# A change to a kernel

A Trainium2 kernel in raw Bass. Each change is traced through the code before it is run; then its result is given, and at the end why.

## The inputs

From the reference program:

~~~python
kernel_name = 'mk_gnn_ffn_d1_gnn_r8_c108a9'
~~~

The reference program's inputs, by name, type and shape:

~~~text
x: float32 [6250, 256]
src: int32 [206250]
dst: int32 [206250]
L0_gnn_W_heads: float32 [8, 64, 256]
L0_gnn_b_heads: float32 [8, 64]
L0_gnn_a_heads: float32 [8, 128]
L0_gnn_g_heads: float32 [8, 64]
L0_gnn_beta_heads: float32 [8, 64]
L0_gnn_W_out: float32 [256, 512]
L0_gnn_b_out: float32 [256]
L0_gnn_a_out: float32 [512]
L0_gnn_g_out: float32 [256]
L0_gnn_beta_out: float32 [256]
L0_ffn_router_w: float32 [8, 256]
L0_ffn_w1: float32 [8, 256, 256]
L0_ffn_b1: float32 [8, 256]
L0_ffn_w2: float32 [8, 256, 256]
L0_ffn_b2: float32 [8, 256]
~~~

## The kernel

This version passes the check below. Parts that the changes do not touch are left out, as marked.

~~~python
import concourse.bass as bass
from concourse import mybir
from contextlib import ExitStack
FP32 = mybir.dt.float32
BF16 = mybir.dt.bfloat16
FP16 = mybir.dt.float16
I32 = mybir.dt.int32
U16 = mybir.dt.uint16
U32 = mybir.dt.uint32
ALU = mybir.AluOpType
ACT = mybir.ActivationFunctionType
AX = mybir.AxisListType
P = 128
NODES = 6250
FEAT = 256
HEADS = 8
HDIM = 64
HD = HEADS * HDIM
# ... lines 19 to 23 left out
BLOCKS = NODES // NB
CHUNK_BLOCKS = 10
CHUNKS = BLOCKS // CHUNK_BLOCKS
assert CHUNKS * CHUNK_BLOCKS == BLOCKS and CHUNK_BLOCKS % 2 == 0 and BLOCKS % 2 == 0 and BLOCKS <= 64
EP = max(p for p in range(1, P + 1) if EDGES % p == 0)
# ... lines 29 to 31 left out
PARTS = 6
PCOLS = ECOLS // PARTS
assert PARTS * PCOLS == ECOLS
PART_TILES = (EP * PCOLS + 2 * (P - 1) * BLOCKS) // P
GROUP = 4
HALVES = 2
MOST_TILES = (EDGES + P * BLOCKS) // P
LANE_GROUPS = 2
STEPS = -(-MOST_TILES // (GROUP * LANE_GROUPS)) * GROUP * LANE_GROUPS
COLS = -(-STEPS // P) * P
GROUPS = STEPS // GROUP
LANE_RING = 2
LANE_CHUNKS = GROUPS // LANE_GROUPS
assert LANE_CHUNKS * LANE_GROUPS == GROUPS
PIECES = 3
DST_LOW = 1024
MAGIC = 1.5 * 2.0 ** 23
# ... lines 49 to 56 stand in the diff
assert LANE_CHUNKS % LANE_RING == 0
EXP_SET = "natural_log_exp_and_others"
ROW1 = HD + HEADS
ROW2 = FEAT + 4
class Chain:
    def __init__(self, eng, sem, base=0):
        self.eng, self.sem, self.base, self.n = eng, sem, base, 0
    def mark(self, ins):
        ins.then_inc(self.sem, 1)
        self.n += 1
    def wait(self):
        self.eng.wait_ge(self.sem, self.base + self.n)
def column(ap, width):
    return ap.unsqueeze(2).to_broadcast([ap.shape[0], ap.shape[1], width])
def middle(ap, count):
    return ap.unsqueeze(1).to_broadcast([ap.shape[0], count, ap.shape[1]])
# ... lines 73 to 83 left out
class Stage:
    def __init__(self, nc, ctx, sems, name):
        self.nc, self.ctx, self.sems, self.name = nc, ctx, sems, name
    def sb(self, name, shape, dt=FP32):
        return self.ctx.enter_context(self.nc.sbuf_tensor(f"{self.name}_{name}", shape, dt))
    def ps(self, name, shape, dt=FP32):
        return self.ctx.enter_context(self.nc.psum_tensor(f"{self.name}_{name}", shape, dt))
    def sem(self, name):
        return self.sems.enter_context(self.nc.semaphore(f"{self.name}_{name}"))
    def block(self):
        return self.ctx.enter_context(self.nc.Block())
def constants(nc, ctx, sems):
    st = Stage(nc, ctx, sems, "const")
    k = {
        "ident": st.sb("ident", [P, P]),
        "iota": st.sb("iota", [P, P]),
# ... lines 100 to 102 left out
    zeroed, counted = st.sem("zeroed"), st.sem("counted")
    with ExitStack() as inner:
        block = inner.enter_context(nc.Block())
        @block.gpsimd
        def _(pool):
            nc.gpsimd.memset(k["ident"][:, :], 0.0).then_inc(zeroed, 1)
# ... lines 109 to 113 left out
            pool.wait_ge(zeroed, 1)
            nc.gpsimd.affine_select(out=k["ident"][:, :], in_=k["ident"][:, :], compare_op=ALU.not_equal,
                                    fill=1.0, base=0, pattern=[[-1, P]], channel_multiplier=1).then_inc(counted, 1)
    return k
def project_heads(nc, ctx, sems, k, x, w_heads, b_heads, a_heads, table1, s_src1, banks, spare):
    st = Stage(nc, ctx, sems, "proj")
    KF, OUT = FEAT // P, 2 * HEADS
    ROWS = 3
# ... lines 122 to 124 left out
    mean, apart, within = (st.sb(n, [NB, CHUNK_BLOCKS]) for n in ("mean", "apart", "within"))
    scale, bias = (st.sb(n, [NB, 2, CHUNK_BLOCKS]) for n in ("scale", "bias"))
# ... lines 127 to 135 left out
    rows = st.sb("rows", [P, ROWS, ROW1])
# ... lines 137 to 140 left out
    s = {n: st.sem(n) for n in names.split()}
    stored, x_loaded = [st.sem(f"stored{n}") for n in range(ROWS)], [st.sem(f"x_loaded{n}") for n in range(2)]
    def begins(b):
        return 60 + 18 * b
    def sync():
        sp = nc.sync
        yield 0
        def load(c):
            chunk = x[c * CHUNK_BLOCKS * NB:(c + 1) * CHUNK_BLOCKS * NB, :].rearrange("(b p) f -> p b f", p=NB)
            for at in (slice(0, EVEN), slice(EVEN, NB)):
                sp.dma_start(x_raw[at, c % 2, :, :], chunk[at, :, :]).then_inc(x_loaded[c % 2], 16)
        load(0)
        load(1)
        for b in range(BLOCKS):
# ... lines 155 to 160 left out
            for at in (slice(0, EVEN), slice(EVEN, NB)):
                sp.dma_start(table1[b * NB + at.start:b * NB + at.stop, :], rows[at, b % ROWS, :]).then_inc(stored[b % ROWS], 16)
        for n in range(ROWS):
            sp.wait_ge(stored[n], 32 * len(range(n, BLOCKS, ROWS)))
    def gpsimd():
# ... lines 166 to 172 left out
        for b in range(BLOCKS):
            yield begins(b) + 28
            pool.wait_ge(s["rows_kept"], b + 1)
            here = rows[0:NB, b % ROWS, :]
# ... lines 177 to 180 left out
        dve, seq = nc.vector, Chain(nc.vector, s["vec"])
# ... lines 182 to 204 left out
    def scalar():
# ... lines 206 to 215 left out
        for odd in range(PER_COLUMN):
            at = slice(odd * HDIM, (odd + 1) * HDIM)
# ... lines 218 to 239 left out
        for when, (what, n) in sorted(steps(), key=lambda one: one[0]):
# ... lines 241 to 244 left out
            elif what == "normal":
                c, at = n // CHUNK_BLOCKS, n % CHUNK_BLOCKS
# ... lines 247 to 249 left out
                act.activation(normed[0:NB, n % 2, :], x_raw[0:NB, c % 2, at, :], ACT.Identity, bias=bias[:, c % 2, at:at + 1],
                               scale=scale[:, c % 2, at:at + 1]).then_inc(s["is_normed"], 1)
# ... lines 252 to 317 left out
def sort_edges(nc, sems, k, src, dst, node_of, local_of, step_info, first_row, lane_rows, projection):
    with ExitStack() as ctx:
        st = Stage(nc, ctx, sems, "sort")
# ... lines 321 to 326 left out
        place = st.sb("place", [EP, PARTS, 2, PCOLS])
# ... lines 328 to 334 left out
        before = st.sb("before", [P, P])
# ... lines 336 to 380 left out
        def scaled_before(n):
            return n // SLOTS * len(SCALED) + sum(at < n % SLOTS for at in SCALED)
# ... lines 383 to 391 left out
        assert TURNS_OUT < SWEEPS and TB <= 4
        step_of = st.sb("step_of", [P, PARTS * TB])
        QUARTER = COLS // 4
        def later(row, rows, dt):
            at = member_all[:, row * 2 * COLS:(row + rows) * 2 * COLS]
            return at.bitcast(dt).rearrange("p (r s) -> p r s", r=rows)
        goes_to = later(0, 2, FP32)
        route = member_all[:, 0:2 * COLS].bitcast(FP16).rearrange("p (u s) -> p u s", u=2)
# ... lines 400 to 406 stand in the diff
        turn_i, before_i = part_i[0:1, 0:STEPS], part2_i[0:1, 0:STEPS]
        names = ("src_loaded dst_loaded zeroed shaped vec is_member counted totals_out placed_start ranked rank_used prefixed "
                 "numbered lane_made scaled slot_made slot_used swept packed_made packed_turned turn_out reach_made step_made "
                 "step_known route_made route_used block_known row_ready laid_out dst_used cast lane_known is_keyed is_spread is_compared picked "
                 "local_made local_turned lane_kept lanes_stored")
        s = {n: st.sem(n) for n in names.split()}
        ps_a, ps_b = st.ps("ps_a", [P, 2, 512]), st.ps("ps_b", [P, 2, 512])
        ps_c, ps_d = st.ps("ps_c", [P, 2, 512]), st.ps("ps_d", [P, 2, 512])
# ... lines 415 to 417 left out
        block = st.block()
        @block.sync
        def _(sp):
            for to, edge_ends, there in ((src_i, src, s["src_loaded"]), (dst_i, dst, s["dst_loaded"])):
                by_row = edge_ends.rearrange("(p t) -> p t", p=EP)
                for at in (slice(0, EVEN), slice(EVEN, EP)):
                    sp.dma_start(to[at, :], by_row[at, :]).then_inc(there, 16)
# ... lines 425 to 429 left out
        def _(pool):
# ... lines 431 to 433 left out
            nc.gpsimd.memset(before[:, :], 1.0).then_inc(s["zeroed"], 1)
            nc.gpsimd.memset(one_column[:, :], 0.0).then_inc(s["zeroed"], 1)
            nc.gpsimd.memset(one_each[:, :], 1.0).then_inc(s["zeroed"], 1)
            nc.gpsimd.memset(far[:, :], 0.0).then_inc(s["zeroed"], 1)
# ... lines 438 to 445 left out
            pool.wait_ge(s["zeroed"], 4)
            nc.gpsimd.affine_select(out=before[:, :], in_=before[:, :], compare_op=ALU.is_gt, fill=0.0, base=0,
                                    pattern=[[1, P]], channel_multiplier=-1)
            nc.gpsimd.affine_select(out=step_back[:, :], in_=k["ident"][:, :], compare_op=ALU.not_equal, fill=-1.0,
                                    base=-1, pattern=[[1, P]], channel_multiplier=-1)
            nc.gpsimd.affine_select(out=one_column[:, :], in_=one_column[:, :], compare_op=ALU.not_equal, fill=1.0,
                                    base=-P, pattern=[[1, 2 * P]], channel_multiplier=0)
            nc.gpsimd.affine_select(out=one_each[:, :], in_=one_each[:, :], compare_op=ALU.is_gt, fill=0.0,
                                    base=BLOCKS, pattern=[[0, 1]], channel_multiplier=-1)
            nc.gpsimd.affine_select(out=far[:, :], in_=far[:, :], compare_op=ALU.not_equal, fill=NOWHERE,
                                    base=-BLOCKS, pattern=[[0, 1]], channel_multiplier=1).then_inc(s["shaped"], 1)
# ... lines 457 to 472 left out
        def _(dve):
# ... lines 474 to 483 left out
            def take_targets():
                dve.wait_ge(s["dst_loaded"], 32)
                seq.mark(nc.vector.tensor_scalar(scratch_i[:, :], dst_i[:, :], 10, None, ALU.logical_shift_right))
                nc.vector.tensor_scalar(src_i[:, :], dst_i[:, :], DST_LOW - 1, None, ALU.bitwise_and).then_inc(s["dst_used"], 1)
# ... lines 488 to 583 left out
            nc.vector.tensor_scalar(at_rank[:, :], k["iota"][:, 0:BLOCKS], rank_of[:, :], None, ALU.is_equal).then_inc(s["is_compared"], 1)
# ... lines 585 to 623 left out
            blocks = block_row[:, 1:STEPS + 1]
            last, here = flags[:, 0, 0:STEPS], flags[:, 1, 0:STEPS]
            def by_group(row):
                return row.rearrange("p (g j) -> p g j", j=GROUP)
            def numbers_of(row):
# ... lines 629 to 634 stand in the diff
                yield
                seq.mark(nc.vector.tensor_tensor(last, blocks, block_row[:, 2:STEPS + 2], ALU.not_equal))
                yield
                seq.mark(nc.vector.tensor_copy(turn_i, blocks))
                yield
                seq.wait()
                seq.mark(nc.vector.scalar_tensor_tensor(before_i, blocks, -1.0, last, ALU.add, ALU.add))
# ... lines 642 to 649 stand in the diff
                spread = here.rearrange("p (g a b) -> p g a b", a=GROUP // NOWHERES, b=NOWHERES)
                place = numbers_of(32)[:, :, 1, :].rearrange("p g (a b) -> p g a b", b=NOWHERES)
                seq.mark(nc.vector.tensor_tensor(spread, blocks.rearrange("p (g a b) -> p g a b", a=GROUP // NOWHERES, b=NOWHERES),
                                                 nowhere, ALU.subtract))
                yield
                seq.wait()
                seq.mark(bank_of(numbers_of(64)[:, :, 1, :], turn_i))
                yield
                seq.mark(nc.vector.tensor_tensor(here, here, last, ALU.mult))
# ... lines 659 to 664 stand in the diff
                w = min(P, PART_TILES - n % TB * P)
                if n >= 2:
                    dve.wait_ge(s["route_used"], n - 1)
                nc.vector.tensor_scalar(route[0:w, n % 2, :], count_all_h[0:w, :], step_of[0:w, n:n + 1], None,
                                        ALU.is_equal).then_inc(s["route_made"], 1)
# ... lines 670 to 674 left out
            for _ in numbers_of_banks:
                pass
            for half, ps in enumerate((ps_a, ps_b)):
                seq.mark(nc.vector.tensor_scalar(final_i[:, 2 * half * QUARTER:2 * (half + 1) * QUARTER].rearrange("p (q t) -> p q t", q=2),
                                                 ps[:, :, 0:QUARTER], 16.0, k["iota_p"][:, :], ALU.mult, ALU.max))
# ... lines 680 to 694 left out
        def _(act):
# ... lines 696 to 700 left out
            nc.scalar.activation(row_of[:, :, :], column(row_at[:, :], P), ACT.Copy).then_inc(s["row_ready"], 1)
            for part in range(PARTS):
                extra.upto(keyed_at(part, BLOCKS - 1))
                act.wait_ge(s["numbered"], part + 1)
                nc.scalar.activation(total[:, :], ps_d[:, 0, 0:PCOLS], ACT.Copy).then_inc(s["totals_out"], 1)
# ... lines 706 to 708 left out
            for q in range(4):
                of_step = (ps_c, ps_d)[q // 2][:, q % 2, 0:QUARTER]
                at, n = q * QUARTER, min(QUARTER, STEPS - q * QUARTER)
                nc.scalar.activation(step_info[0:1, at:at + n], of_step[32:33, 0:n], ACT.Copy)
                nc.scalar.activation(block_row[:, 1 + at:1 + at + n], of_step[0:1, 0:n], ACT.Copy, bias=-1.0).then_inc(s["block_known"], 1)
            def scale_columns(part, first, last):
                for n in range(part * PCOLS + first * COLUMNS, part * PCOLS + last * COLUMNS):
                    slot, value_at = n % SLOTS, slice(n, n + 1)
                    if slot in SCALED:
# ... lines 718 to 721 left out
                        nc.scalar.activation(by_lane[:, slot, 1, :], plain_lane[:, made % LANES_AHEAD, :], ACT.Copy,
                                             scale=high[:, value_at]).then_inc(s["scaled"], 1)
            def take_sums(part):
# ... lines 725 to 728 left out
                nc.scalar.activation(packed[:, 1, :], ps_b[:, part % 2, 0:PART_TILES], ACT.Copy, scale=64.0).then_inc(s["packed_made"], 1)
            def take_turned(part):
                act.wait_ge(s["packed_turned"], (part + 1) * TB)
                for t in range(TB):
                    w = min(P, PART_TILES - t * P)
                    nc.scalar.activation(packed_t[0:w, part, t, :, :], ps_c[0:w, t // 2, t % 2 * 2 * P:(t % 2 + 1) * 2 * P]
                                         .rearrange("p (n l) -> p n l", l=P), ACT.Copy).then_inc(s["turn_out"], 1)
# ... lines 736 to 750 left out
        def _(pe):
# ... lines 752 to 756 left out
            for part in range(PARTS):
# ... lines 758 to 768 left out
                if kept["scored"]:
                    pe.wait_ge(kept["rows"], kept["scored"])
# ... lines 771 to 792 left out
            pe.wait_ge(kept["rows"], BLOCKS)
# ... lines 794 to 838 left out
            for part in range(PARTS):
# ... lines 840 to 850 left out
                for ps in both_numbers:
                    ins = nc.tensor.matmul(ps, zeros_h[:, 0:P], zeros_h[:, :], start=False, stop=True)
# ... lines 853 to 861 left out
                                               route[0:w, n % 2, q * QUARTER:(q + 1) * QUARTER],
                                               start=n == number == 0, stop=n == PARTS * TB - 1 and number == 1)
                ins.then_inc(s["route_used"], 1)
            pe.wait_ge(s["local_made"], 1)
            for t in range(COLS // P):
# ... lines 867 to 877 stand in the diff
def aggregate_heads(nc, sems, k, s, gathered, lanes_in, table, s_src, node_of, local_of, step_info, lane_rows, sums_of, beside):
    with ExitStack() as ctx:
        st = Stage(nc, ctx, sems, "heads")
        row, width, heads = ROW1, HD, HEADS
        RING = HEADS_RING
        HOTS = 3
        TURNS = 3
# ... lines 885 to 887 left out
        rows = st.sb("rows", [P, RING, GROUP, row])
        hot = st.sb("hot", [P, HOTS, GROUP, P])
        hot_t = st.sb("hot_t", [P, TURNS, GROUP * P], BF16)
        lanes = st.sb("lanes", [P, LANE_RING, LANE_GROUPS * GROUP * P], BF16)
        pieces = st.sb("pieces", [P, BLOCKS, PIECES, heads], BF16)
        rest = hot[:, :, :, :].rearrange("p u j l -> p (u j l)")[:, 0:2 * BLOCKS * heads]\
# ... lines 894 to 897 left out
        banks = st.ps("banks", [P, SUM_BANKS * 512])
# ... lines 899 to 901 left out
        iota = ps_k[:, 512 - P:512]
# ... lines 903 to 905 left out
        block = st.block()
        @block.sync
        def _(sp):
# ... lines 909 to 918 left out
        @block.gpsimd
        def _(pool):
            for g in range(GROUPS):
                for j in range(GROUP):
                    step = g * GROUP + j
                    if g >= RING and j % 2 == 0:
                        pool.wait_ge(s["summed"], (g - RING) * GROUP + j + 2)
                    nc.gpsimd.indirect_dma_start(
                        out=rows[:, g % RING, j, :], out_offset=None, in_=table[:, :],
                        in_offset=bass.IndirectOffsetOnAxis(ap=node_of[:, step:step + 1], axis=0)).then_inc(gathered[g % RING], 16)
        def flush_info(g, engine):
            _, found = nc.values_load_multi_w_load_instructions(
# ... lines 931 to 937 stand in the diff
        def _(dve):
            seq = Chain(dve, s["split"])
            extra = Beside(*(work() for work in works["vector"]))
            def make_turn(g):
                n, part = g // LANE_GROUPS, g % LANE_GROUPS
                dve.wait_ge(lanes_in[n % LANE_RING], 16 * (n // LANE_RING + 1))
                if g >= TURNS:
                    dve.wait_ge(s["scored"], g - TURNS + 1)
                nc.vector.tensor_scalar(hot_t[:, g % TURNS, :],
                                        lanes[:, n % LANE_RING, part * GROUP * P:(part + 1) * GROUP * P],
                                        k["iota_p"][:, :], None, ALU.is_equal).then_inc(s["turn_made"], 1)
            def make_hot(g):
                if g >= HOTS:
                    dve.wait_ge(s["summed"], (g - HOTS + 1) * GROUP)
                nc.vector.tensor_tensor(hot[:, g % HOTS, :, :], middle(iota[:, :], GROUP),
# ... lines 953 to 959 left out
            def add_target(g):
                dve.wait_ge(gathered[g % RING], (g // RING + 1) * 16 * GROUP)
                dve.wait_ge(s["reduced"], g + 1)
                nc.vector.tensor_tensor(score[:, g % 3, :, :], score[:, g % 3, :, :],
                                        rows[:, g % RING, :, width:width + heads], ALU.add).then_inc(s["added"], 1)
# ... lines 965 to 968 left out
            def weigh(g, j):
                by_head = rows[:, g % RING, j, 0:width].rearrange("p (h d) -> p h d", h=heads)
                nc.vector.tensor_tensor(by_head, by_head, column(near[:, g % 2, j, :], width // heads), ALU.mult)\
                    .then_inc(s["ready"], 1)
            nc.vector.memset(zeros[:, :], 0.0).then_inc(s["zeroed"], 1)
            nc.vector.tensor_copy(iota[:, :], k["iota"][:, :])
# ... lines 975 to 992 left out
            for g in range(GROUPS):
                dve.wait_ge(s["is_weight"], g + 1)
# ... lines 995 to 1016 left out
        def _(act):
            def make_weight(g):
                act.wait_ge(s["leaky"], g + 1)
                nc.scalar.activation(weight[:, g % 3, :, :], score[:, g % 3, :, :], ACT.Exp, scale=-1.0)\
                    .then_inc(s["is_weight"], 1)
# ... lines 1022 to 1025 left out
            for g in range(GROUPS):
                info = flush_info(g, mybir.EngineType.Activation)
                for j in range(GROUP):
                    step, bank, place = g * GROUP + j, info[j], info[GROUP + j]
                    act.wait_ge(s["summed"], step + 1)
                    if step >= NOWHERES:
                        act.wait_ge(s["taken"], step - NOWHERES + 1)
                    nc.scalar.activation(sums_of[:, bass.ds(place * width, width)], banks[:, bass.ds(bank, width)], ACT.Copy)\
                        .then_inc(s["taken"], 1)
# ... lines 1035 to 1039 left out
        def _(pe):
            pe.wait_ge(s["zeroed"], 1)
# ... lines 1042 to 1045 left out
            blocks = {}
            def source_scores(g):
                if g % IDS == 0:
                    first, count = g * GROUP, min(IDS, GROUPS - g) * GROUP
                    _, found = nc.values_load_multi_w_load_instructions(
                        step_info[0:1, first:first + count], engines=(mybir.EngineType.PE,), min_val=0, max_val=BLOCKS - 1,
                        skip_runtime_bounds_check_because="the sort writes them within bounds")
# ... lines 1053 to 1062 left out
            def bank_info(g):
                _, found = nc.values_load_multi_w_load_instructions(
                    step_info[64:65, g * 2 * GROUP:(g + 1) * 2 * GROUP], engines=(mybir.EngineType.PE,), min_val=0,
                    max_val=(SUM_BANKS - 1) * 512, skip_runtime_bounds_check_because="the sort writes them within bounds")
# ... lines 1067 to 1070 left out
            for g in range(GROUPS):
                info = bank_info(g)
                pe.wait_ge(s["hot_made"], g + 1)
                for j in range(GROUP):
                    step = g * GROUP + j
                    if step >= SUM_BANKS - 1:
                        pe.wait_ge(s["taken"], step - SUM_BANKS + 2)
                    nc.tensor.matmul(banks[:, bass.ds(info[GROUP + j], 2)], zeros[:, :], zeros[:, 0:2],
                                     start=True, stop=True, skip_group_check=True)
                    pe.wait_ge(s["ready"], step + 1)
                    nc.tensor.matmul(banks[:, bass.ds(info[j], width)], hot[:, g % HOTS, j, :], rows[:, g % RING, j, 0:width],
                                     start=False, stop=True, skip_group_check=True).then_inc(s["summed"], 1)
                    if j == SCORES_BEHIND and g + SCORE_AHEAD < GROUPS:
                        source_scores(g + SCORE_AHEAD)
                    extra.upto(step)
            extra.upto(None)
# ... lines 1087 to 1093 stand in the diff
        TURN_AHEAD = LEAD + BATCH
        rows = st.sb("rows", [P, RING, GROUP, ROW2])
        hot = st.sb("hot", [P, HOTS, GROUP, P])
        hot_t = st.sb("hot_t", [P, TURNS, GROUP * P], BF16)
        lanes = st.sb("lanes", [P, LANE_RING, LANE_GROUPS * GROUP * P], BF16)
        pieces = st.sb("pieces", [P, BLOCKS, PIECES], BF16)
        rest = st.sb("rest", [P, 2, BLOCKS])
# ... lines 1101 to 1110 stand in the diff
        block = st.block()
        def block_ids(engine, first_group):
            first, count = first_group * GROUP, min(BATCH, GROUPS - first_group) * GROUP
            _, found = nc.values_load_multi_w_load_instructions(
                step_info[96:97, first:first + count], engines=(engine,), min_val=0, max_val=BLOCKS - 1,
                skip_runtime_bounds_check_because="the sort writes them within bounds")
            return [nc.s_assert_within(v, 0, BLOCKS - 1, skip_runtime_bounds_check_because="a block") for v in found]
        @block.sync
        def _(sp):
            extra = Beside(*(work() for work in works["sync"]))
            for n in range(LANE_CHUNKS):
                extra.upto((n * LANE_GROUPS - TURN_AHEAD - 2) * GROUP)
                if n >= LANE_RING:
                    sp.wait_ge(s["turn_made"], base["turn_made"] + (n - LANE_RING + 1) * LANE_GROUPS)
# ... lines 1125 to 1128 left out
                if n == LANE_RING:
                    for there, here in loads:
                        sp.dma_start(there, here).then_inc(loaded, 16)
            extra.upto(None)
            sp.wait_ge(loaded, 16 * len(loads))
        @block.gpsimd
        def _(pool):
            for g in range(GROUPS):
                for j in range(GROUP):
                    step = g * GROUP + j
                    if g >= RING and j % HALVES == 0:
                        pool.wait_ge(s["summed"], base["summed"] + (g - RING) * GROUP + j + HALVES)
                    nc.gpsimd.indirect_dma_start(
                        out=rows[:, g % RING, j, :], out_offset=None, in_=table[:, :],
                        in_offset=bass.IndirectOffsetOnAxis(ap=node_of[:, step:step + 1], axis=0)).then_inc(gathered[g % RING], 16)
        @block.vector
# ... lines 1145 to 1151 stand in the diff
                if g >= TURNS:
                    dve.wait_ge(s["scored"], base["scored"] + (g - TURNS) // BATCH + 1)
                nc.vector.tensor_scalar(hot_t[:, g % TURNS, :],
                                        lanes[:, n % LANE_RING, part * GROUP * P:(part + 1) * GROUP * P],
                                        k["iota_p"][:, :], None, ALU.is_equal).then_inc(s["turn_made"], 1)
            def reduce_pieces(batch):
                dve.wait_ge(s["scored"], base["scored"] + batch + 1)
                nc.vector.tensor_reduce(picked[:, batch % 2, :],
                                        ps_s[:, 0:BATCH * GROUP * PIECES].rearrange("p (j c) -> p j c", c=PIECES),
                                        AX.X, ALU.add).then_inc(s["reduced"], 1)
            def add_target(g):
                dve.wait_ge(gathered[g % RING], gathered_base[g % RING] + (g // RING + 1) * 16 * GROUP)
                dve.wait_ge(s["reduced"], base["reduced"] + g // BATCH + 1)
                nc.vector.tensor_tensor(score[:, g % 3, :], picked[:, g // BATCH % 2, g % BATCH * GROUP:(g % BATCH + 1) * GROUP],
                                        rows[:, g % RING, :, FEAT], ALU.add).then_inc(s["added"], 1)
            def make_leaky(g):
                dve.wait_ge(s["added"], base["added"] + g + 1)
                nc.vector.scalar_tensor_tensor(score[:, g % 3, :], score[:, g % 3, :], SLOPE, score[:, g % 3, :], ALU.mult, ALU.max)\
                    .then_inc(s["leaky"], 1)
            def weigh(g, j):
# ... lines 1172 to 1188 stand in the diff
            seq.wait()
            seq.mark(nc.vector.tensor_copy(pieces[:, :, 1], rest[:, 0, :]))
            seq.wait()
            seq.mark(nc.vector.tensor_tensor(rest[:, 1, :], rest[:, 0, :], pieces[:, :, 1], ALU.subtract))
            seq.wait()
# ... lines 1194 to 1232 stand in the diff
        def _(act):
            def make_weight(g):
                act.wait_ge(s["leaky"], base["leaky"] + g + 1)
                nc.scalar.activation(weight[:, g % 3, :], score[:, g % 3, :], ACT.Exp, scale=-1.0).then_inc(s["is_weight"], 1)
            extra = Beside(*(work() for work in works["scalar"]))
# ... lines 1238 to 1247 stand in the diff
        def _(pe):
            def source_scores(batch):
                blocks = block_ids(mybir.EngineType.PE, batch * BATCH)
                pe.wait_ge(s["turn_made"], base["turn_made"] + (batch + 1) * BATCH)
                if batch:
                    pe.wait_ge(s["reduced"], base["reduced"] + batch)
                flat = pieces[:, :, :].rearrange("p b c -> p (b c)")
                for n in range(BATCH * GROUP):
                    turn = (batch * BATCH + n // GROUP) % TURNS
                    ins = nc.tensor.matmul(ps_s[:, n * PIECES:(n + 1) * PIECES], hot_t[:, turn, n % GROUP * P:(n % GROUP + 1) * P],
                                           flat[:, bass.ds(blocks[n] * PIECES, PIECES)], start=True, stop=True)
                ins.then_inc(s["scored"], 1)
            extra = Beside(*(work() for work in works["tensor"]))
# ... lines 1261 to 1274 stand in the diff
            extra.upto(None)
def project_out(nc, ctx, sems, k, taken, src_split, s_src1, sums1, g_heads, beta_heads, w_out, b_out, a_out, first_row, table2, s_src2):
    st = Stage(nc, ctx, sems, "mid")
    OUT = FEAT + 2
    RQ, KQ = FEAT // P, HD // P
    FRONT = KQ * NB
    SHARES = 4
    work = st.sb("work", [P, RQ, HD])
# ... lines 1283 to 1288 left out
    rows = st.sb("rows", [P, ROW2])
    b_wide, ones = rows[:, 0:RQ * P].rearrange("p (r o) -> p r o", o=P), rows[:, 0:P]
    stats = st.sb("stats", [NB, HEADS, 6])
    mean, apart, within = (st.sb(n, [NB, HEADS]) for n in ("mean", "apart", "within"))
    root, newton, scale, bias = (st.sb(n, [NB, HEADS]) for n in ("root", "newton", "scale", "bias"))
# ... lines 1294 to 1298 left out
    s = {n: st.sem(n) for n in names.split()}
    def sync():
# ... lines 1301 to 1314 left out
        for rank in range(BLOCKS):
            yield done_by(rank) + LATE + 32
            sp.wait_ge(s["rows_made"], rank + 1)
            _, (first,) = nc.values_load_multi_w_load_instructions(
                first_row[:, rank:rank + 1], engines=(mybir.EngineType.SP,), min_val=0, max_val=NODES - NB,
                skip_runtime_bounds_check_because="the sort writes them within bounds")
            for at in (slice(0, EVEN), slice(EVEN, NB)):
                sp.dma_start(table2[bass.ds(first + at.start, at.stop - at.start), :], rows[at, :]).then_inc(s["stored"], 16)
        yield STEPS + LATE + 44
        sp.wait_ge(s["stored"], 32 * BLOCKS)
    def vector():
        dve, seq = nc.vector, Chain(nc.vector, s["vec"])
# ... lines 1327 to 1343 left out
        for rank in range(BLOCKS):
            done = done_by(rank) + LATE
            yield done + 3
            dve.wait_ge(taken, done_by(rank))
# ... lines 1348 to 1373 left out
            dve.scalar_tensor_tensor(bias[:, :], mean[:, :], -1.0, scale[:, :], ALU.mult, ALU.mult).then_inc(s["scaled"], 1)
# ... lines 1375 to 1385 left out
        act, seq = nc.scalar, Chain(nc.scalar, s["act_seq"])
# ... lines 1387 to 1395 left out
        for rank in range(BLOCKS):
# ... lines 1397 to 1421 left out
    def tensor():
# ... lines 1423 to 1425 left out
        for q in range(KQ):
            if q == 2:
                yield 11
            for r in range(RQ):
                at = q % 2 * FEAT + r * P
# ... lines 1431 to 1449 left out
        for rank in range(BLOCKS):
# ... lines 1451 to 1470 left out
def experts(nc, ctx, sems, k, taken, loaded, weights_loaded, s_src1, sums2, x, g_out, beta_out, router_w, w1_sb, b1, w2_sb, b2, first_row, out):
    st = Stage(nc, ctx, sems, "moe")
# ... lines 1473 to 1488 left out
        st.sb(n, [NB, 1]) for n in ("root_1", "root_2", "newton", "scale_1", "scale_2", "more", "less"))
# ... lines 1490 to 1504 left out
    s = {n: st.sem(n) for n in names.split()}
    x_loaded, stored = [st.sem(f"x_loaded{n}") for n in range(4)], [st.sem(f"stored{n}") for n in range(2)]
# ... lines 1507 to 1512 left out
    def first_node(rank):
        _, (node,) = nc.values_load_multi_w_load_instructions(
            first_row[:, rank:rank + 1], engines=(mybir.EngineType.SP,), min_val=0, max_val=NODES - NB,
            skip_runtime_bounds_check_because="the sort writes them within bounds")
        return node
    def sync():
# ... lines 1519 to 1534 left out
        sp.dma_start(router_rows[:, :], router_w).then_inc(s["loaded"], 16)
        sp.dma_start(g_row[:, :], g_out.partition_broadcast(NB)).then_inc(s["loaded"], 16)
        sp.dma_start(beta_row[:, :], beta_out.partition_broadcast(NB)).then_inc(s["loaded"], 16)
# ... lines 1538 to 1541 left out
        for rank in range(BLOCKS):
# ... lines 1543 to 1550 left out
        for half in range(2):
            sp.wait_ge(stored[half], 64 * len(range(half, PAIRS, 2)))
    def front_vector():
        dve, seq = nc.vector, Chain(nc.vector, s["vec"])
        def finish_root(root, spread, scale):
# ... lines 1556 to 1559 left out
            seq.mark(dve.tensor_scalar(newton[:, :], newton[:, :], -0.5, 1.5, ALU.mult, ALU.add))
            seq.wait()
            seq.mark(dve.tensor_tensor(scale[:, :], root[:, :], newton[:, :], ALU.mult))
            seq.wait()
        for rank in range(BLOCKS):
# ... lines 1565 to 1571 stand in the diff
            yield done + 10
            if rank == 0:
                dve.wait_ge(s["loaded"], 48)
            dve.wait_ge(s["is_root_1"], rank + 1)
            finish_root(root_1, spread_1, scale_1)
# ... lines 1577 to 1583 left out
            seq.mark(dve.scalar_tensor_tensor(given_h, given_h, 0.0, x_raw[:, pair % 2, half, :], ALU.max, ALU.add))
            seq.wait()
            dve.scalar_tensor_tensor(first_h, power[:, half, :], 1.0, given_h, ALU.min, ALU.add).then_inc(s["is_first"], 1)
# ... lines 1587 to 1634 left out
                seq.mark(dve.tensor_tensor(pick[:, n, :, :], middle(k["iota"][0:NB, 0:EXPERTS], 2),
                                           column(top_no[:, :, n], EXPERTS), ALU.is_equal))
# ... lines 1637 to 1641 left out
            here = combine[:, pair % 2, :, :]
            seq.mark(dve.tensor_tensor(here, pick[:, 0, :, :], pick[:, 1, :, :], ALU.add))
            seq.wait()
            dve.tensor_tensor(here, here, column(share[:, :], EXPERTS), ALU.mult).then_inc(s["combined"], 1)
    def body_vector():
        dve = nc.vector
        for pair in range(PAIRS):
            here = result[:, pair % 2, :, :]
            for e in range(-1, EXPERTS):
# ... lines 1651 to 1653 left out
                if e < 0:
                    dve.wait_ge(s["is_base"], 2 * (pair + 1))
                    dve.tensor_tensor(here, sums_ps, here, ALU.add).then_inc(s["sums_used"], 1)
# ... lines 1657 to 1663 left out
    def front_scalar():
        act, seq = nc.scalar, Chain(nc.scalar, s["act_seq"])
        yield 24
        act.wait_ge(s["router_turned"], 1)
        act.activation(router_t[:, :, :], ps_x[:, 0:KQ * EXPERTS].rearrange("p (q e) -> p q e", q=KQ), ACT.Copy).then_inc(s["router_kept"], 1)
        for rank in range(BLOCKS):
            done, pair, half = done_by(rank) + LATE_OUT, rank // 2, rank % 2
            for ready, root, spread, is_root, at in ((s["var_1"], root_1, spread_1, s["is_root_1"], 5), (s["var_2"], root_2, spread_2, s["is_root_2"], 16)):
# ... lines 1672 to 1675 left out
                act.activation(root[:, :], root[:, :], ACT.Exp, scale=-0.5).then_inc(is_root, 1)
                if at == 5:
                    yield done + 10
                    act.wait_ge(s["is_given"], rank + 1)
                    act.activation(power[:, half, :], given[:, half, :], ACT.Exp).then_inc(s["is_power"], 1)
# ... lines 1681 to 1710 left out
    def front_tensor():
        pe = nc.tensor
        yield 20
        pe.wait_ge(s["loaded"], 48)
# ... lines 1715 to 1717 left out
        for rank in range(BLOCKS):
            done, pair, half = done_by(rank) + LATE_OUT, rank // 2, rank % 2
# ... lines 1720 to 1743 left out
    def body_tensor():
        pe = nc.tensor
        def sums_of(number):
# ... lines 1747 to 1765 left out
        pe.wait_ge(loaded, 16 * weights_loaded)
# ... lines 1767 to 1785 left out
def build(nc, t):
    with ExitStack() as ctx, ExitStack() as sems:
# ... lines 1788 to 1792 left out
        step_info = shared.sb("step_info", [P, GROUPS * 2 * GROUP], I32)
# ... lines 1794 to 1799 left out
        ffn = {n: t["L0_ffn_" + n] for n in "router_w w1 b1 w2 b2".split()}
        def projection(inner, banks, spare):
            return project_heads(nc, inner, sems, k, t["x"], gnn["W_heads"], gnn["b_heads"], gnn["a_heads"], table1, s_src1, banks, spare)
        sort_edges(nc, sems, k, t["src"], t["dst"], node_of, local_of, step_info, first_row, lane_rows, projection)
        agg = {n: shared.sem("agg_" + n) for n in EACH_TURN}
# ... lines 1805 to 1811 stand in the diff
            aggregate_heads(nc, sems, k, agg, gathered, lanes_in, table1, s_src1, node_of, local_of, step_info, lane_rows, sums1, project)
        late = Stage(nc, ctx, sems, "late")
        sums2 = late.sb("sums2", [P, BLOCKS * FEAT])
        w1_sb = late.sb("w1", [P, FEAT // P, EXPERTS, FEAT])
        w2_sb = late.sb("w2", [P, FEAT // P, EXPERTS, FEAT])
        loads = [(sb[:, q, :, :], w[:, q * P:(q + 1) * P, :].rearrange("e p f -> p e f"))
                 for sb, w in ((w1_sb, ffn["w1"]), (w2_sb, ffn["w2"])) for q in range(FEAT // P)]
        def mix(inner, taken, loaded, count):
            return experts(nc, inner, sems, k, taken, loaded, count, s_src1, sums2, t["x"], gnn["g_out"], gnn["beta_out"], ffn["router_w"],
                           w1_sb, ffn["b1"], w2_sb, ffn["b2"], first_row, t["out"])
        aggregate_out(nc, sems, k, agg, gathered, lanes_in, table2, s_src2, node_of, local_of, step_info, lane_rows, sums2, mix, loads)
def kernel(**inputs):
    import numpy as np
    import concourse.bacc as bacc
    from concourse.bass_utils import run_bass_kernel_spmd as run
    nc = bacc.Bacc("TRN2", target_bir_lowering=False, num_devices=1)
    arrays, tensors = {}, {}
    for name, value in inputs.items():
# ... lines 1830 to 1833 left out
    return run(nc, [arrays], core_ids=[0]).results[0]["out"]
~~~

## The check

Each version is built for the chip and then run in the instruction-level simulator with its race detector on. The run must end, and the outputs must be finite and agree with the reference within bounds. A version can fail by a data race, a semaphore race, a deadlock, NaN or inf, wrong values, a read of memory that it has not written, or a refusal by the build. The simulator fills memory that was never written with NaN and refuses most reads of bytes that still belong to an earlier tile. The race detector takes semaphore waits and drains, with what follows from them, as order. Queue order serves between TensorE's matmuls and transposes, except in the row-tile case below; on another engine it does not order a compute instruction's write after an earlier compute instruction's read, whatever the distance. It also counts as data races, when nothing orders them, two engines on one PSUM bank and 32-partition quadrant, reads included; two matmuls from different row tiles of one tiling mode into one bank and quadrant; and two Pool instructions in which different Q7 cores both read or both write the same 16 partitions, the cores being counted from each operand's start partition. A wait on an engine's compute instruction covers its earlier compute instructions. Most reads of SBUF or PSUM bytes last written under another tensor's name are refused, padding included.

## Change 1, to the kernel above

~~~diff
--- before.py
+++ after.py
@@ -49,8 +49,10 @@
 TILE_SHIFT = P.bit_length() - 1
 assert 1 << TILE_SHIFT == P
 SUM_BANKS = 4
-assert SUM_BANKS & (SUM_BANKS - 1) == 0
-NOWHERES = 2
+assert SUM_BANKS & (SUM_BANKS - 1) == 0 and FEAT == 1 << 8
+NOWHERES = 1
+ALONE = -(-3 * BLOCKS // GROUP)
+BACK = 3
 NOWHERE = 100000.0
 NO_NODE = 1000.0
 HEADS_RING, OUT_RING = 6, 9
@@ -400,7 +402,7 @@
         final_i, part_i, part2_i = (later(r, 1, I32)[:, 0, :] for r in (2, 3, 4))
         flags = later(5, 2, FP32)[0:1, :, :]
         assert GROUP % NOWHERES == 0
-        nowhere = k["iota"][0:1, BLOCKS:BLOCKS + NOWHERES].unsqueeze(1).unsqueeze(1)\
+        nowhere = k["iota"][0:1, BLOCKS - NOWHERES:BLOCKS].unsqueeze(1).unsqueeze(1)\
             .to_broadcast([1, GROUPS, GROUP // NOWHERES, NOWHERES])
         lane_t = st.sb("lane_t", [P, COLS // P, P], BF16)
         block_row = st.sb("block_row", [1, STEPS + 2])
@@ -629,6 +631,8 @@
                 return step_info[row:row + 1, :].rearrange("p (g k j) -> p g k j", k=2, j=GROUP)
             def bank_of(info, block):
                 return nc.vector.tensor_scalar(info, by_group(block), SUM_BANKS - 1, 9, ALU.bitwise_and, ALU.logical_shift_left)
+            def half_bank_of(info, block):
+                return nc.vector.tensor_scalar(info, block, SUM_BANKS - 1, 8, ALU.bitwise_and, ALU.logical_shift_left)
             def bank_numbers():
                 dve.wait_ge(s["block_known"], 4)
                 seq.mark(nc.vector.tensor_copy(step_info[96:97, 0:STEPS], blocks))
@@ -642,8 +646,12 @@
                 yield
                 seq.mark(bank_of(numbers_of(64)[:, :, 0, :], turn_i))
                 yield
+                seq.mark(half_bank_of(step_info[96:97, STEPS:2 * STEPS], turn_i))
+                yield
                 seq.wait()
                 seq.mark(bank_of(numbers_of(32)[:, :, 0, :], before_i))
+                yield
+                seq.mark(half_bank_of(step_info[0:1, STEPS:2 * STEPS], before_i))
                 yield
                 seq.mark(nc.vector.tensor_scalar(turn_i, blocks, 1.0, None, ALU.add))
                 yield
@@ -659,6 +667,17 @@
                 yield
                 seq.wait()
                 seq.mark(nc.vector.tensor_tensor(place, spread, nowhere, ALU.add))
+                yield
+                firsts, nexts = by_group(blocks)[:, :, 0], by_group(block_row[:, 1 + GROUP:STEPS + 1])[:, :, 0]
+                ended, taken_to = flags[:, 0, 0:GROUPS], flags[:, 0, GROUPS:2 * GROUPS]
+                seq.mark(nc.vector.tensor_tensor(ended[:, 0:GROUPS - 1], firsts[:, 0:GROUPS - 1], nexts, ALU.not_equal))
+                seq.mark(nc.vector.memset(ended[:, GROUPS - 1:GROUPS], 1.0))
+                yield
+                seq.wait()
+                seq.mark(nc.vector.scalar_tensor_tensor(taken_to, firsts, 1.0 - BLOCKS, ended, ALU.add, ALU.mult))
+                yield
+                seq.wait()
+                seq.mark(nc.vector.tensor_scalar(numbers_of(32)[:, ALONE:GROUPS, 1, 0], taken_to[:, ALONE:GROUPS], BLOCKS - 1.0, None, ALU.add))
             numbers_of_banks = bank_numbers()
             dve.wait_ge(s["step_made"], 1)
             for n in range(PARTS * TB):
@@ -867,11 +886,12 @@
                 ins = nc.tensor.transpose((ps_c, ps_d)[t // 8][:, t // 4 % 2, t % 4 * P:(t % 4 + 1) * P],
                                           local_of[:, t * P:(t + 1) * P], k["ident"][:, :])
             ins.then_inc(s["local_turned"], 1)
+def takes_by(step):
+    return min(step, ALONE * GROUP) + max(0, -(-step // GROUP) - ALONE)
 def done_by(rank):
     return STEPS if rank == BLOCKS - 1 else MOST_TILES * (rank + 1) // BLOCKS
 AHEAD = 2
 LATE = 4
-ADDED_LATE = 3
 LATE_OUT = LATE + 2 * GROUP
 EACH_TURN = {"zeroed": 1, "split": 4, "is_split": 1, "hot_made": GROUPS, "turn_made": GROUPS, "scored": GROUPS, "reduced": GROUPS,
              "added": GROUPS, "leaky": GROUPS, "is_weight": GROUPS, "brought": GROUPS, "ready": STEPS, "summed": STEPS, "taken": STEPS}
@@ -931,7 +951,7 @@
                 step_info[32:33, g * 2 * GROUP:(g + 1) * 2 * GROUP], engines=(engine,), min_val=0,
                 max_val=SUM_BANKS * 512, skip_runtime_bounds_check_because="the sort writes them within bounds")
             bank = [nc.s_assert_within(v, 0, (SUM_BANKS - 1) * 512, skip_runtime_bounds_check_because="a bank") for v in found[0:GROUP]]
-            place = [nc.s_assert_within(v, 0, BLOCKS + NOWHERES - 1, skip_runtime_bounds_check_because="a block or none")
+            place = [nc.s_assert_within(v, 0, BLOCKS - 1, skip_runtime_bounds_check_because="a block or none")
                      for v in found[GROUP:2 * GROUP]]
             return bank + place
         @block.vector
@@ -1087,7 +1107,7 @@
 def aggregate_out(nc, sems, k, s, gathered, lanes_in, table, s_src, node_of, local_of, step_info, lane_rows, sums_of, beside, loads):
     with ExitStack() as ctx:
         st = Stage(nc, ctx, sems, "out")
-        RING, HOTS, TURNS, BANKS = OUT_RING, 6, 10, 3
+        RING, HOTS, TURNS = OUT_RING, 6, 10
         BATCH, LEAD = 4, 6
         BATCHES = GROUPS // BATCH
         assert BATCHES * BATCH == GROUPS
@@ -1101,10 +1121,10 @@
         score = st.sb("score", [P, 3, GROUP])
         weight = st.sb("weight", [P, 3, GROUP])
         picked = st.sb("picked", [P, 2, BATCH * GROUP])
-        banks = st.ps("banks", [P, BANKS, HALVES, FEAT])
+        banks = st.ps("banks", [P, SUM_BANKS * FEAT])
         ps_s = st.ps("ps_s", [P, 512])
         base = EACH_TURN
-        loaded = st.sem("loaded")
+        loaded, emptied = st.sem("loaded"), st.sem("emptied")
         gathered_base = [16 * GROUP * len(range(u, GROUPS, HEADS_RING)) if u < HEADS_RING else 0 for u in range(RING)]
         lanes_base = 16 * LANE_CHUNKS // LANE_RING
         works = beside(ctx, s["taken"], loaded, len(loads))
@@ -1145,7 +1165,6 @@
         def _(dve):
             seq = Chain(dve, s["split"], base["split"])
             extra = Beside(*(work() for work in works["vector"]))
-            places = {}
             def make_turn(g):
                 n, part = g // LANE_GROUPS, g % LANE_GROUPS
                 dve.wait_ge(lanes_in[n % LANE_RING], lanes_base + 16 * (n // LANE_RING + 1))
@@ -1172,17 +1191,7 @@
                 step = g * GROUP + j
                 nc.vector.tensor_scalar(hot[:, g % HOTS, j, :], k["iota"][:, :], local_of[:, step:step + 1],
                                         weight[:, g % 3, j:j + 1], ALU.is_equal, ALU.mult).then_inc(s["ready"], 1)
-            def add_bank(run):
-                for step in range(run * HALVES, (run + 1) * HALVES):
-                    if step % (BATCH * GROUP) == 0:
-                        places["now"] = block_ids(mybir.EngineType.DVE, step // GROUP)
-                    place = places["now"][step % (BATCH * GROUP)]
-                    if step % HALVES == 0:
-                        dve.wait_ge(s["summed"], base["summed"] + (run + 1) * HALVES)
-                    if step:
-                        dve.wait_ge(s["taken"], base["taken"] + step)
-                    here = sums_of[:, bass.ds(place * FEAT, FEAT)]
-                    nc.vector.tensor_tensor(here, banks[:, run % BANKS, step % HALVES, :], here, ALU.add).then_inc(s["taken"], 1)
+            nc.vector.memset(banks[:, :], 0.0).then_inc(s["zeroed"], 1)
             seq.mark(nc.vector.tensor_copy(pieces[:, :, 0], s_src[:, :]))
             seq.wait()
             seq.mark(nc.vector.tensor_tensor(rest[:, 0, :], s_src[:, :], pieces[:, :, 0], ALU.subtract))
@@ -1194,39 +1203,29 @@
             nc.vector.tensor_copy(pieces[:, :, 2], rest[:, 1, :]).then_inc(s["is_split"], 1)
             for g in range(TURN_AHEAD):
                 make_turn(g)
-            nc.vector.memset(sums_of[:, :], 0.0).then_inc(s["zeroed"], 1)
             reduce_pieces(0)
             for g in range(AHEAD):
                 add_target(g)
                 make_leaky(g)
-            dve.wait_ge(s["zeroed"], base["zeroed"] + 1)
-            for g in range(GROUPS + 2):
-                if g < GROUPS:
-                    dve.wait_ge(s["is_weight"], base["is_weight"] + g + 1)
-                    if g >= HOTS:
-                        dve.wait_ge(s["summed"], base["summed"] + (g - HOTS + 1) * GROUP)
-                    weigh(g, 0)
+            for g in range(GROUPS):
+                dve.wait_ge(s["is_weight"], base["is_weight"] + g + 1)
+                if g >= HOTS:
+                    dve.wait_ge(s["summed"], base["summed"] + (g - HOTS + 1) * GROUP)
+                weigh(g, 0)
                 if (g + AHEAD + 1) % BATCH == 0 and g + AHEAD + 1 < GROUPS:
                     reduce_pieces((g + AHEAD + 1) // BATCH)
                 extra.upto(g * GROUP)
-                if g < GROUPS:
-                    weigh(g, 1)
+                weigh(g, 1)
                 if g + AHEAD < GROUPS:
                     add_target(g + AHEAD)
-                if ADDED_LATE <= g * HALVES < STEPS // HALVES + ADDED_LATE:
-                    add_bank(g * HALVES - ADDED_LATE)
                 extra.upto(g * GROUP + 1)
-                if g < GROUPS:
-                    weigh(g, 2)
+                weigh(g, 2)
                 if g + AHEAD < GROUPS:
                     make_leaky(g + AHEAD)
                 if g + TURN_AHEAD < GROUPS:
                     make_turn(g + TURN_AHEAD)
                 extra.upto(g * GROUP + 2)
-                if g < GROUPS:
-                    weigh(g, 3)
-                if ADDED_LATE <= g * HALVES + 1 < STEPS // HALVES + ADDED_LATE:
-                    add_bank(g * HALVES + 1 - ADDED_LATE)
+                weigh(g, 3)
                 extra.upto(g * GROUP + 3)
             extra.upto(None)
         @block.scalar
@@ -1238,10 +1237,31 @@
             act.preload_act_table_set(EXP_SET)
             for g in range(AHEAD):
                 make_weight(g)
+            def words(row, at, most):
+                _, (value,) = nc.values_load_multi_w_load_instructions(
+                    step_info[row:row + 1, at:at + 1], engines=(mybir.EngineType.Activation,), min_val=0, max_val=most,
+                    skip_runtime_bounds_check_because="the sort writes them within bounds")
+                return nc.s_assert_within(value, 0, most, skip_runtime_bounds_check_because="a half bank, a block or none")
+            def take(bank_at, place_at, summed, takes):
+                bank = words(0, STEPS + bank_at, (SUM_BANKS - 1) * FEAT)
+                place = words(32, place_at, BLOCKS - 1)
+                here = banks[:, bass.ds(bank, FEAT)]
+                act.wait_ge(s["summed"], base["summed"] + summed)
+                if takes:
+                    act.wait_ge(s["taken"], base["taken"] + takes)
+                nc.scalar.activation(sums_of[:, bass.ds(place * FEAT, FEAT)], here, ACT.Copy).then_inc(s["taken"], 1)
+                act.wait_ge(s["taken"], base["taken"] + takes + 1)
+                nc.scalar.activation(here, k["iota"][:, 0:1].to_broadcast([P, FEAT]), ACT.Copy, scale=0.0).then_inc(emptied, 1)
             for g in range(GROUPS):
                 extra.upto(g * GROUP)
                 if g + AHEAD < GROUPS:
                     make_weight(g + AHEAD)
+                if g < ALONE:
+                    for j in range(GROUP):
+                        step = g * GROUP + j
+                        take(step, g * 2 * GROUP + GROUP + j, step + 1, step)
+                else:
+                    take(g * GROUP + GROUP - 1, g * 2 * GROUP + GROUP, (g + 1) * GROUP, takes_by(g * GROUP))
                 extra.upto(g * GROUP + GROUP - 1)
             extra.upto(None)
         @block.tensor
@@ -1261,14 +1281,20 @@
             pe.wait_ge(s["is_split"], base["is_split"] + 1)
             for batch in range(LEAD // BATCH + 1):
                 source_scores(batch)
+            pe.wait_ge(s["zeroed"], base["zeroed"] + 1)
             for g in range(GROUPS):
+                _, here = nc.values_load_multi_w_load_instructions(
+                    step_info[96:97, STEPS + g * GROUP:STEPS + (g + 1) * GROUP], engines=(mybir.EngineType.PE,), min_val=0,
+                    max_val=(SUM_BANKS - 1) * FEAT, skip_runtime_bounds_check_because="the sort writes them within bounds")
+                if g >= ALONE:
+                    pe.wait_ge(emptied, takes_by((g if g < ALONE + BACK + 1 else g - BACK + 1) * GROUP))
                 for j in range(GROUP):
-                    step, run = g * GROUP + j, (g * GROUP + j) // HALVES
-                    if step % HALVES == 0 and run >= BANKS:
-                        pe.wait_ge(s["taken"], base["taken"] + (run - BANKS + 1) * HALVES)
+                    step = g * GROUP + j
+                    if g < ALONE and step >= SUM_BANKS - 1:
+                        pe.wait_ge(emptied, step - SUM_BANKS + 2)
                     pe.wait_ge(s["ready"], base["ready"] + step + 1)
-                    nc.tensor.matmul(banks[:, run % BANKS, step % HALVES, :], hot[:, g % HOTS, j, :], rows[:, g % RING, j, 0:FEAT],
-                                     start=True, stop=True).then_inc(s["summed"], 1)
+                    nc.tensor.matmul(banks[:, bass.ds(here[j], FEAT)], hot[:, g % HOTS, j, :], rows[:, g % RING, j, 0:FEAT],
+                                     start=False, stop=True, skip_group_check=True).then_inc(s["summed"], 1)
                     if j == 0 and (g + LEAD) % BATCH == 0 and g + LEAD < GROUPS:
                         source_scores((g + LEAD) // BATCH)
                     extra.upto(step)
@@ -1565,7 +1591,7 @@
             done, pair, half = done_by(rank) + LATE_OUT, rank // 2, rank % 2
             given_h, first_h = given[:, half, :], first[:, half, :]
             yield done + 3
-            dve.wait_ge(taken, EACH_TURN["taken"] + done_by(rank))
+            dve.wait_ge(taken, EACH_TURN["taken"] + takes_by(done_by(rank)))
             seq.mark(dve.bn_stats(stats[:, :], sums2[0:NB, rank * FEAT:(rank + 1) * FEAT]))
             seq.wait()
             dve.bn_aggr(spread_1[:, :], stats[:, :]).then_inc(s["var_1"], 1)
@@ -1805,7 +1831,7 @@
         gathered = [shared.sem(f"gathered{u}") for u in range(max(HEADS_RING, OUT_RING))]
         lanes_in = [shared.sem(f"lanes_in{u}") for u in range(LANE_RING)]
         with ExitStack() as heads:
-            sums1 = heads.enter_context(nc.sbuf_tensor("sums1", [P, (BLOCKS + NOWHERES) * HD], FP32))
+            sums1 = heads.enter_context(nc.sbuf_tensor("sums1", [P, BLOCKS * HD], FP32))
             def project(inner, taken, src_split):
                 return project_out(nc, inner, sems, k, taken, src_split, s_src1, sums1, gnn["g_heads"], gnn["beta_heads"], gnn["W_out"], gnn["b_out"],
                                    gnn["a_out"], first_row, table2, s_src2)
~~~

### Trace

1. The hunks in order.
   - Constants: `NOWHERES` 2 to 1, new `ALONE`, `BACK`, and an assert `FEAT == 1 << 8`.
   - Sort: `nowhere` becomes iota column `BLOCKS - 1`.
   - Sort: `half_bank_of` (shift by 8) is added.
   - Sort: half-bank numbers go to `step_info` rows 96 and 0, columns `STEPS:2*STEPS`.
   - Sort: `ended` and `taken_to` in `flags[:, 0]` give per-group places in row 32, slot `[1, 0]`, for groups from `ALONE`.
   - `takes_by` is added and `ADDED_LATE` removed.
   - Heads: the place bound becomes `BLOCKS - 1`.
   - Out: `banks` shrinks from 3x2x256 to 4x256 fp32, and a semaphore `emptied` is new.
   - Out, Vector: `add_bank` and the memset of `sums_of` go; a memset of `banks` arrives.
   - Out, Scalar: `take` copies a half bank to `sums_of` and zeroes it.
   - Out, TensorE: `start=False` into a register-held half bank, with waits on `emptied`.
   - Experts: the wait uses `takes_by`. `sums1` loses two slots.

2. Sizes. The definition of `NB` is left out; 6250 nodes and `BLOCKS <= 64`, a multiple of 10, point to NB = 125 and BLOCKS = 50. Then `ALONE` = ceil(150/4) = 38, so the first 152 steps are taken one by one. `step_info` is `GROUPS * 2 * GROUP` = 2*STEPS wide, so columns `STEPS:2*STEPS` exist. The printed writers of row 0 and row 96 otherwise use columns below STEPS only.

3. Are the new sort operations ordered? `half_bank_of(..., turn_i)` reads `turn_i` and the next `seq.wait()` stands before `tensor_scalar(turn_i, blocks, 1.0, ...)` rewrites it. `before_i` is written, then `seq.wait()`, then read by both bank operations. Block 0 gives before = -1, and -1 & 3 = 3, a legal half bank at 768. `ended` overwrites `last`; the last reader is `tensor_tensor(here, here, last, ALU.mult)`, marked and covered by the `seq.wait()` in front of the `place` write. `place` itself is covered by the wait before `taken_to`, so the overwrite of slot `[1, 0]` follows it. `nexts` has (STEPS-4)/4 = GROUPS-1 entries, matching `firsts[:, 0:GROUPS - 1]`. These close.

4. Does one take per group lose a block? `done_by` fits ranks in ascending tile count. If a block that covers step 150 or later had at most 3 tiles, all before it would have too, and step 150 would not be reached. So blocks from group 38 on have at least 4 tiles and a group holds at most one end.
   - A ends at 4g+1: step 4g+3 lies in A+1 and is not last, so before = A and the place is `firsts` = A.
   - A ends at 4g+3: before = A, same place.
   - No end: bank A-1, already emptied, goes to BLOCKS-1.
   - The last group has `ended` = 1, place 49; its bank is right provided the final element of `block_row` differs from 49, which the earlier code needed as well.
   The selection is right.

5. Does slot `[1, 0]` damage aggregate_heads, which reads the same row 32 as `info[GROUP + j]`? For g >= 38 with A ending at 4g+2, step 4g now writes bank A-1 to place A instead of nowhere. Step 4g+2 then writes bank A to place A. With NOWHERES = 1 the Scalar wait is `taken >= step`, so the two writes are ordered. The reader in project_out waits for `done_by(rank)`, not earlier than the end. Where step 4g itself is last, the place is A either way. Nowhere writes to place 49 all precede the final one at STEPS-1. Heads stays right, and `sums1` with 50 slots is wide enough.

6. Accumulation bits in the out stage. `nc.vector.memset(banks[:, :], 0.0)` increments `zeroed`, and TensorE waits `base["zeroed"] + 1`. With `start=False` a clear bit overwrites and a set bit adds onto 0; the Trainium skill's PSUM page names exactly this seed of 0 as safe. After the Scalar zeroing the bits are still set and the next block adds onto zero. Values close.

7. Which physical banks do the half banks occupy? `banks` is `[P, SUM_BANKS * FEAT]` = 1024 fp32 = 4096 bytes per partition: two 2 KiB PSUM banks. Half bank (block & 3) << 8 gives element 0, 256, 512, 768. Blocks 0 and 1 share physical bank 0; blocks 2 and 3 share physical bank 1. In heads the shift is 9, one whole bank per block. The replaced out code put a pair of steps into one bank, and its Vector reads waited for `summed` of the whole run while TensorE waited for `taken` of the run before reusing the bank.

8. Can Scalar and TensorE be on one physical bank unordered? Suppose block 0 ends at step e.
   - Scalar `take(e)`: bank 0, waits `summed >= e + 1`, reads `banks[:, 0:256]`, increments `taken`, waits, then writes zeros and increments `emptied`.
   - TensorE step e+1: waits `emptied >= e + 1 - 2 = e - 1` and `ready >= e + 2`, then writes `banks[:, 256:512]`.
   `emptied >= e - 1` covers takes 0 to e-2 only. `ready` comes from Vector `weigh`, which waits for `is_weight` and `summed`, neither behind take(e). So matmul e+1 and take(e) have no order, and both touch physical bank 0 on all four quadrants. If block 1 has several steps, each non-last step takes the half bank of block 0 while matmuls of block 1 go on into its other half, the same conflict repeated.

9. Does the grouped region avoid it? At group g >= 42 the wait is `takes_by((g - 2) * GROUP)`, covering takes of groups up to g-3. Takes of groups g-2 and g-1 may run beside the matmuls of group g. Take g-1 inside an odd block A uses half bank A-1, in the same 2 KiB as A. Only groups 38 to 41 wait for all earlier takes, and even there the take for group g, up to 40, waits for `summed` of its four steps while the next group is held: those are ordered. The rest is not.

10. Is a disjoint half a defence? The Trainium skill's PSUM page says that the collision is judged by bank and 32-partition quadrant, not address, and measured ScalarE against TensorE at disjoint columns of one bank as an error. The check counts it as a data race too. Actual byte overlap is avoided: in the alone region PE is at most two steps ahead and never reaches the block that reuses the taken half bank. That does not help the bank rule.

11. A second place on Scalar: the zeroing increments `emptied`, but the next `take` waits only for `taken`. Consecutive idle takes read the half bank just zeroed with no wait on `emptied`. Whether queue order serves for this read after write is not settled by the printed rules, so it ranks lower.

12. Deadlock check. Take g needs `summed` of group g; matmuls of group 38 need takes of groups below 38, `takes_by(152)` = 152, and each needs only earlier matmuls. `takes_by(STEPS)` = 152 + GROUPS - 38 equals the number of takes, so the experts' last wait can be met. No cycle.

13. Weighing. Sort numbers, places, bits and counts hold. The unordered Scalar read and zeroing of one half bank beside TensorE writes to the other half of the same PSUM bank holds from the first steps of the out stage, on every schedule, since no wait links them. The forecast is a data race by PSUM bank conflict.

Verdict before the run: it fails with a data race (chance of passing: 5 in 100).

### Result

The version failed with a data race.

~~~text
RaceCondition: Single-core race (core 0)
READ(out_banks) without proper synchronization with prior op WRITE(out_banks) which is Activation instruction #5286, but this READ is only synchronized with Activation instructions through #5285.
Prior Instruction I-131250 : ACT Activation wait:S[shared_agg_taken]>=1665 out=[dt.float32@out_banks_set:R[Activation_tmp_131240][[1024, 128], [1, 256]]] in=[dt.float32@const_iota_set:[[128, 128], [0, 256]], 0, 0, 0] func=ActivationFunctionType.Copy  update:S[out_emptied]++1
Current Instruction I-131269 : ACT Activation out=[dt.float32@late_sums2_set:R[Activation_tmp_131267][[12800, 128], [1, 256]]] in=[dt.float32@out_banks_set:R[Activation_tmp_131261][[1024, 128], [1, 256]], 0, 1, 0] func=ActivationFunctionType.Copy  update:S[shared_agg_taken]++1
~~~

## Trying a fix

Step 11: I-131250 is the zeroing that increments `emptied`; I-131269 is the next take's read, synchronized only through #5285. `take` must wait on `emptied`. Steps 8 and 9 remain a separate fault: neighbouring blocks need different PSUM banks, and TensorE must follow older takes.

~~~diff
--- before.py
+++ after.py
@@ -53,5 +53,4 @@
 NOWHERES = 1
 ALONE = -(-3 * BLOCKS // GROUP)
-BACK = 3
 NOWHERE = 100000.0
 NO_NODE = 1000.0
@@ -633,5 +632,5 @@
                 return nc.vector.tensor_scalar(info, by_group(block), SUM_BANKS - 1, 9, ALU.bitwise_and, ALU.logical_shift_left)
             def half_bank_of(info, block):
-                return nc.vector.tensor_scalar(info, block, SUM_BANKS - 1, 8, ALU.bitwise_and, ALU.logical_shift_left)
+                return nc.vector.tensor_scalar(info, block, SUM_BANKS // 2 - 1, 9, ALU.bitwise_and, ALU.logical_shift_left)
             def bank_numbers():
                 dve.wait_ge(s["block_known"], 4)
@@ -1249,5 +1248,5 @@
                 act.wait_ge(s["summed"], base["summed"] + summed)
                 if takes:
-                    act.wait_ge(s["taken"], base["taken"] + takes)
+                    act.wait_ge(emptied, takes)
                 nc.scalar.activation(sums_of[:, bass.ds(place * FEAT, FEAT)], here, ACT.Copy).then_inc(s["taken"], 1)
                 act.wait_ge(s["taken"], base["taken"] + takes + 1)
@@ -1287,10 +1286,8 @@
                     step_info[96:97, STEPS + g * GROUP:STEPS + (g + 1) * GROUP], engines=(mybir.EngineType.PE,), min_val=0,
                     max_val=(SUM_BANKS - 1) * FEAT, skip_runtime_bounds_check_because="the sort writes them within bounds")
-                if g >= ALONE:
-                    pe.wait_ge(emptied, takes_by((g if g < ALONE + BACK + 1 else g - BACK + 1) * GROUP))
                 for j in range(GROUP):
                     step = g * GROUP + j
-                    if g < ALONE and step >= SUM_BANKS - 1:
-                        pe.wait_ge(emptied, step - SUM_BANKS + 2)
+                    if step >= 2 and (g < ALONE or j < 2):
+                        pe.wait_ge(emptied, takes_by(g * GROUP) + j - 1)
                     pe.wait_ge(s["ready"], base["ready"] + step + 1)
                     nc.tensor.matmul(banks[:, bass.ds(here[j], FEAT)], hot[:, g % HOTS, j, :], rows[:, g % RING, j, 0:FEAT],
~~~

Each take now follows the previous zeroing. Block parity selects offset 0 or 512, so neighbours use different banks. Only the newest take can overlap a matmul: step s beside take s-1, or a group's first step beside the previous group's take, always opposite parity. PSUM size is unchanged. The main risk is a wait cycle or race through left-out expert work; each new TensorE wait itself needs only earlier matmuls. Chance of passing: 77 in 100.

The patched version passed the check.

The run confirms that the simulator accepts the patched version, which was not run on a chip. The patch cures the reported pair; the bank and TensorE hunks were never tested alone. It gives up the overlap that `BACK` allowed, and half of each 2 KiB bank. The claim of opposite parity needs block numbers that rise by one at a time along the steps, which left-out lines of the sort decide.

The forecast's "needs only earlier matmuls" is too narrow: on Scalar a take also queues behind `make_weight(g + AHEAD)`, which waits for `leaky`, and expert work.

## Why change 1 failed

The check's rule decides: only semaphore waits and drains, with what follows from them, order such a pair on Scalar. Before the change nothing in the out stage zeroed a bank: `start=True` overwrote it and Vector read it after `summed`.

For this pair only the checker objects. A take that re-reads the half bank just emptied is idle, and its value goes to place `BLOCKS - 1`, which the final take overwrites. The bank sharing can do harm on a chip, whenever the two engines access the bank at the same time.

The trace in hindsight. The trace reached the outcome by another cause than the reported one: it rested on steps 8 and 13 and ranked step 11 lower.
Step 11 is false in "not settled by the printed rules": among compute instructions the check grants queue order only between TensorE's matmuls and transposes, except in the row-tile case.
Step 13 is false in "from the first steps": while block 0 lasts, its idle takes use element 768 in the second bank and its matmuls element 0 in the first. The sharing starts with block 0's last take.
Step 12 is too narrow in "each needs only earlier matmuls": it leaves out the same Scalar work ahead of a take.
The bank conflict follows from the code, but the failing run did not report it; the patched version removes it by block parity and the TensorE waits. The stride 12800 confirms `BLOCKS` = 50. Step 4's ascending tile counts rested on left-out lines.

To carry over. When a routine on an engine other than TensorE reads a region and then rewrites it, check that a wait or drain orders the next call's read after the rewrite. A wait that covers only the copy before the rewrite does not.
